# Layer 0 attention: row-maximum reduction interleaved with the head-1 sums one head-half at a time, with the unit schedule and the query prefetch moved

A Trainium2 kernel in raw Bass, reviewed for correctness before it was run.

## The reference

~~~python
import numpy as np
import jax
import jax.numpy as jnp
def _softmax(x, axis=-1):
    return jax.nn.softmax(x, axis=axis)
def _gelu(x):
    return jax.nn.gelu(x, approximate=True)
def _silu(x):
    return jax.nn.silu(x)
def _sigmoid(x):
    return jax.nn.sigmoid(x)
def _layernorm(x, axis=-1, eps=1e-05):
    m = jnp.mean(x, axis=axis, keepdims=True)
    v = jnp.var(x, axis=axis, keepdims=True)
    return (x - m) / jnp.sqrt(v + eps)
def _scatter_add(tgt, idx, src, axis=0):
    return tgt.at[idx].add(src)
def _segment_sum(src, seg, n):
    return jax.ops.segment_sum(src, seg, n)
kernel_name = 'mk_adj_preln_d2_adj_r2_454f95'
def setup_inputs(seed: int=0):
    np.random.seed(seed)
    _w = jnp.asarray
    def _rec_inputs():
        import jax
        import jax.numpy as jnp
        _gk = jax.random.key(seed)
        x = -0.0005207 + 1.001 * jax.random.normal(jax.random.fold_in(_gk, 1), (4096, 128), jnp.float32)
        _a = jax.random.bernoulli(jax.random.fold_in(_gk, 2), 0.000976562, (4096, 4096))
        _a = jnp.logical_or(_a, jnp.swapaxes(_a, -1, -2))
        _a = jnp.logical_or(_a, jnp.eye(4096, dtype=bool))
        adj = _a.astype(jnp.int32)
        return (x, adj)
    x, adj = _rec_inputs()
    def _L0_gnn_setup():
        import jax, jax.numpy as jnp
        import numpy as np
        SIZE_U = 2048
        SIZE_V = 2048
        N = SIZE_U + SIZE_V
        D_IN = 128
        QK_DIM = 128
        V_DIM = 128
        HEADS = 2
        DH = QK_DIM // HEADS
        DV = V_DIM // HEADS
        SCALE = DH ** (-0.5)
        NEG_INF = -9000000000000000.0
        key = jax.random.key(seed)
        ks = jax.random.split(key, 8)
        s = 1.0 / np.sqrt(D_IN)
        x = jax.random.normal(ks[0], (N, D_IN), jnp.float32)
        adj = jax.random.randint(ks[1], (N, N), 0, 2, jnp.int32)
        Wq = jax.random.normal(ks[2], (D_IN, QK_DIM), jnp.float32) * s
        Wk = jax.random.normal(ks[3], (D_IN, QK_DIM), jnp.float32) * s
        Wv = jax.random.normal(ks[4], (D_IN, V_DIM), jnp.float32) * s
        weightr = jax.random.normal(ks[5], (V_DIM, V_DIM), jnp.float32) * s
        weightd = jax.random.normal(ks[6], (V_DIM, V_DIM), jnp.float32) * s
        bias = jnp.zeros((V_DIM,), jnp.float32)
        return {'x': x, 'adj': adj, 'Wq': Wq, 'Wk': Wk, 'Wv': Wv, 'weightr': weightr, 'weightd': weightd, 'bias': bias}
    _L0_gnn_all = _L0_gnn_setup()
    _L0_gnn_in = {k: v for k, v in _L0_gnn_all.items() if k in ('Wq', 'Wk', 'Wv', 'weightr', 'weightd', 'bias')}
    del _L0_gnn_all
    def _L1_gnn_setup():
        import jax, jax.numpy as jnp
        import numpy as np
        N = 4096
        D_IN = 128
        D_OUT = 128
        ALPHA = 0.2
        key = jax.random.key(seed)
        k_x, k_adj, k_w, k_a1, k_a2 = jax.random.split(key, 5)
        xx = jax.random.normal(k_x, (N, D_IN), dtype=jnp.float32)
        adj_hat = jax.random.randint(k_adj, (N, N), 0, 2, dtype=jnp.int32)
        weight = jax.random.normal(k_w, (D_IN, D_OUT), dtype=jnp.float32) * (1.0 / np.sqrt(D_IN))
        weight_a1 = jax.random.normal(k_a1, (D_OUT, 1), dtype=jnp.float32) * (1.0 / np.sqrt(D_OUT))
        weight_a2 = jax.random.normal(k_a2, (D_OUT, 1), dtype=jnp.float32) * (1.0 / np.sqrt(D_OUT))
        return {'xx': xx, 'adj_hat': adj_hat, 'weight': weight, 'weight_a1': weight_a1, 'weight_a2': weight_a2}
    _L1_gnn_all = _L1_gnn_setup()
    _L1_gnn_in = {k: v for k, v in _L1_gnn_all.items() if k in ('weight', 'weight_a1', 'weight_a2')}
    del _L1_gnn_all
    return {'x': x, 'adj': adj, 'L0_gnn_Wq': _L0_gnn_in['Wq'], 'L0_gnn_Wk': _L0_gnn_in['Wk'], 'L0_gnn_Wv': _L0_gnn_in['Wv'], 'L0_gnn_weightr': _L0_gnn_in['weightr'], 'L0_gnn_weightd': _L0_gnn_in['weightd'], 'L0_gnn_bias': _L0_gnn_in['bias'], 'L1_gnn_weight': _L1_gnn_in['weight'], 'L1_gnn_weight_a1': _L1_gnn_in['weight_a1'], 'L1_gnn_weight_a2': _L1_gnn_in['weight_a2']}
def reference(x, adj, L0_gnn_Wq, L0_gnn_Wk, L0_gnn_Wv, L0_gnn_weightr, L0_gnn_weightd, L0_gnn_bias, L1_gnn_weight, L1_gnn_weight_a1, L1_gnn_weight_a2):
    import jax
    import jax.numpy as jnp
    def _L0_gnn_ref(x, adj, Wq, Wk, Wv, weightr, weightd, bias):
        import jax, jax.numpy as jnp
        import numpy as np
        SIZE_U = 2048
        SIZE_V = 2048
        N = SIZE_U + SIZE_V
        D_IN = 128
        QK_DIM = 128
        V_DIM = 128
        HEADS = 2
        DH = QK_DIM // HEADS
        DV = V_DIM // HEADS
        SCALE = DH ** (-0.5)
        NEG_INF = -9000000000000000.0
        q = (x @ Wq).reshape(N, HEADS, DH)
        k = (x @ Wk).reshape(N, HEADS, DH)
        v = (x @ Wv).reshape(N, HEADS, DV)
        scores = jnp.einsum('nhd,mhd->hnm', q * SCALE, k)
        scores = jnp.where(adj[None, :, :] > 0, scores, NEG_INF)
        attn = jax.nn.softmax(scores, axis=-1)
        sat = jnp.einsum('hnm,mhd->nhd', attn, v).reshape(N, V_DIM)
        out = jnp.concatenate([sat[:SIZE_U] @ weightr, sat[SIZE_U:] @ weightd], axis=0)
        out = out + bias
        return jax.nn.leaky_relu(out, negative_slope=0.01)
    def _L1_gnn_ref(xx, adj_hat, weight, weight_a1, weight_a2):
        import jax, jax.numpy as jnp
        import numpy as np
        N = 4096
        D_IN = 128
        D_OUT = 128
        ALPHA = 0.2
        h = jnp.matmul(xx, weight)
        f_1 = jnp.matmul(h, weight_a1)
        f_2 = jnp.matmul(h, weight_a2)
        e = jax.nn.leaky_relu(f_1 + f_2.T, negative_slope=ALPHA)
        masked = jnp.where(adj_hat > 0, e, -jnp.inf)
        attention = jax.nn.softmax(masked, axis=-1)
        h_prime = jnp.matmul(attention, h)
        return h_prime
    h = jnp.maximum(_layernorm(x, axis=-1), 0.0)
    x = x + _L0_gnn_ref(h, adj, L0_gnn_Wq, L0_gnn_Wk, L0_gnn_Wv, L0_gnn_weightr, L0_gnn_weightd, L0_gnn_bias)
    h = jnp.maximum(_layernorm(x, axis=-1), 0.0)
    x = x + _L1_gnn_ref(h, adj, L1_gnn_weight, L1_gnn_weight_a1, L1_gnn_weight_a2)
    return x
_drawn_inputs = setup_inputs
def setup_inputs(seed=0):
    import zlib
    import numpy as np
    out = dict(_drawn_inputs(seed))
    spreads = {'L0_gnn_bias': (0.0, 0.1)}
    factors = {'L1_gnn_weight_a1': 3.012}
    for name, (base, spread) in spreads.items():
        noise = np.random.default_rng([zlib.crc32(name.encode()), seed]).standard_normal(out[name].shape)
        drawn = base * np.exp(spread * noise) if base else spread * noise
        out[name] = jnp.asarray(drawn.astype(out[name].dtype))
    for name, factor in factors.items():
        out[name] = (out[name] * factor).astype(out[name].dtype)
    return out
~~~

## The kernel before

This version passed the check below.

Parts that the change does not touch are left out, as marked.

~~~python
from contextlib import ExitStack
import concourse.bass as bass
from concourse import mybir
from concourse.alu_op_type import AluOpType as ALU
F32 = mybir.dt.float32
F32R = mybir.dt.float32r
BF16 = mybir.dt.bfloat16
I32 = mybir.dt.int32
ACT = mybir.ActivationFunctionType
AX = mybir.AxisListType
P = 128
N = 4096
D = 128
HEADS = 2
DH = D // HEADS
CH = 512
NCH = N // CH
NT = N // P
TPC = CH // P
GROUPS = N // CH
UNITS = TPC * GROUPS
STAGES = 4
EPS = 1e-5
MASKED = -float(2 ** 53)
SCALE = float(DH) ** -0.5
SLOPE0 = 0.01
SLOPE1 = 0.2
LOWEST = -3.0e38
FIRST_UNIT, LAST_UNIT = 4, 28
FIRST_TOP, LAST_TOP = 3, 25
AHEAD = 3
def spread(count, first, last, m):
    return [v for v in range(count) if first + v * (last - first + 1) // count == m]
def halves_at(m):
    return spread(HEADS * UNITS, FIRST_UNIT, LAST_UNIT, m)
def tops_at(m):
    return spread(UNITS, FIRST_TOP, LAST_TOP, m)
def need(engine, semaphore, value):
    if not isinstance(value, int) or value > 0:
        engine.wait_ge(semaphore, value)
def over_chunks(body):
    def run(engine):
        body(0, 0)
        with engine.Fori(0, (NCH - 2) // 2) as i:
            body(i * 2 + 1, 1)
            body(i * 2 + 2, 0)
        body(NCH - 1, (NCH - 1) % 2)
    return run
def build(nc, x, adj, wq, wk, wv, wo, bias, w1, a12, out):
    q_dram = nc.dram_tensor("q_scaled", (D, N), F32, kind="Internal").ap()
    f1_dram = nc.dram_tensor("f1", (NT, P), F32, kind="Internal").ap()
    x1_dram = nc.dram_tensor("x1", (P, NT, D), F32, kind="Internal").ap()
    mask_dram = nc.dram_tensor("mask", (NCH, P, TPC, N), BF16, kind="Internal").ap()
    with ExitStack() as keep:
        def sb(name, shape, dt, ctx=keep):
            return ctx.enter_context(nc.sbuf_tensor(name, shape, dt))
# ... lines 57 to 69 left out
        shared["nodes_ready"] = keep.enter_context(nc.semaphore("nodes_ready"))
# ... lines 71 to 74 left out
def aggregate(nc, T, tiles):
    for t in tiles:
        last = nc.vector.bn_aggr(T["moments"][:, t, :], T["stats"][:, t, :])
    return last
def norm_factors(nc, dve, T, tiles, part, chain, sqrt_done, var_ready):
    some = slice(tiles[0], tiles[-1] + 1)
# ... lines 81 to 89 left out
def chained(dve, semaphore):
    count = [0]
    def chain(instruction):
        count[0] += 1
        instruction.then_inc(semaphore, 1)
        dve.wait_ge(semaphore, count[0])
    return chain
def layer0(nc, ctx, T, x, adj, wq, wk, wv, wo, bias, q_dram, mask_dram, x1_dram):
    def sb(name, shape, dt):
        return ctx.enter_context(nc.sbuf_tensor(name, shape, dt))
    def sem(name):
        return ctx.enter_context(nc.semaphore("l0_" + name))
# ... lines 102 to 114 left out
    row_max = sb("row_max", [P, HEADS, TPC, GROUPS], F32)
    pause = sb("pause", [P, 1], F32)
    top = sb("top", [P, HEADS * TPC], F32)
    neg_max = sb("neg_max", [P, HEADS * TPC, DH + 1], F32R)
# ... lines 119 to 131 left out
    scores = [ctx.enter_context(nc.psum_tensor(f"scores{b}", [P, HEADS, CH], F32)) for b in range(2)]
    rough = ctx.enter_context(nc.psum_tensor("rough", [P, HEADS, CH], F32))
    weighted = ctx.enter_context(nc.psum_tensor("weighted", [P, CH], F32))
    misc = ctx.enter_context(nc.psum_tensor("misc", [P, CH], F32))
    rough_banks = [rough[:, 0, :], rough[:, 1, :], misc[:]]
    ps_t = weighted
    ps_k = [scores[0][:, 0, :], scores[0][:, 1, :]]
# ... lines 139 to 148 left out
    adj_loaded = [sem(f"adj{s}") for s in range(STAGES)]
    mask_done, mask_stored = sem("mask"), sem("mask_stored")
    pool_converted, dve_converted = sem("pool_converted"), sem("dve_converted")
    rough_done, rough_read = sem("rough"), sem("rough_read")
    max_done, max_turned, max_row = sem("max"), sem("max_turned"), sem("max_row")
    scores_done, exp_done, pv_done = sem("scores"), sem("exp"), sem("pv")
# ... lines 155 to 161 left out
    NORM_PARTS = [range(2 * TPC), range(2 * TPC, NT)]
    LAG = 2
    PER_GROUP = TPC * HEADS
    NEPI = 5
    with nc.Block() as block:
        @block.sync
        def _(sp):
# ... lines 169 to 171 left out
            sp.dma_start(bias_all[:], bias.partition_broadcast(P)).then_inc(b_loaded, 16)
            def load_adjacency(c, units=range(UNITS)):
                for u in units:
                    g, j = u // TPC, u % TPC
                    if not (isinstance(c, int) and c == 0):
                        sp.wait_ge(mask_done, c * UNITS + (u - STAGES + 1))
                    elif j < TPC - 1:
                        need(sp, pool_converted, (g - 1) * (TPC - 1) + (j + 1))
                    else:
                        need(sp, dve_converted, g)
                    rows = adj_t[bass.ds(c * TPC + j, 1), :, g * CH:(g + 1) * CH]
                    sp.dma_start(staged[:, u % STAGES, :],
                                 rows.rearrange("o p m -> (o p) m")).then_inc(adj_loaded[u % STAGES], 16)
            def load_q(c):
                need(sp, q_low_done, c * HEADS)
                for h in range(HEADS):
                    for twice in range(2):
                        sp.dma_start(q_raw[twice * DH:(twice + 1) * DH, h, :],
                                     q_dram[h * DH:(h + 1) * DH, bass.ts(c, CH)]).then_inc(q_raw_loaded, 16)
            load_adjacency(0, range(2 * STAGES))
            sp.wait_ge(q_stored, 16)
            load_q(0)
            load_adjacency(0, range(2 * STAGES, UNITS))
            sp.wait_ge(q_stored, 16 * NCH)
            def chunk(c, par):
                sp.wait_ge(mask_done, (c + 1) * UNITS)
                sp.dma_start(mask_dram[bass.ds(c, 1)].rearrange("o p t m -> (o p) t m"),
                             mask[:, par]).then_inc(mask_stored, 16)
                if not isinstance(c, int) or c + 1 < NCH:
                    load_q(c + 1)
                    load_adjacency(c + 1)
                elif c == NCH - 1:
                    sp.wait_ge(scores_done, c * NT)
                    sp.wait_ge(x1_stored, (NCH - 2) * 16)
                    before = (NCH - 2) * CH
                    sp.dma_start(nodes1[:, 0:before], x1_dram.rearrange("p t d -> p (t d)")[:, 0:before]
                                 ).then_inc(T["nodes_ready"], 16)
                if not isinstance(c, int) or c > 0:
                    store_x1(c - 1)
                load_x(c)
            def store_x1(e):
                sp.wait_ge(epilogue, (e + 2) * NEPI)
                sp.dma_start(x1_dram[:, bass.ds(e * TPC, TPC), :],
                             y[:].rearrange("p (t d) -> p t d", t=TPC)).then_inc(x1_stored, 16)
                if isinstance(e, int) and e >= NCH - 2:
                    sp.dma_start(nodes1[:, e * CH:(e + 1) * CH], y[:]).then_inc(T["nodes_ready"], 16)
            def load_x(e):
                need(sp, x1_stored, e * 16)
                sp.dma_start(x_rows[:].rearrange("p (t d) -> p t d", t=TPC),
                             x_t[:, bass.ds(e * TPC, TPC), :]).then_inc(x_rows_loaded, 16)
                sp.dma_start(w_now[:], wo[bass.ds(e // (NCH // 2), 1)]
                             .rearrange("o d e -> (o d) e")).then_inc(x_rows_loaded, 16)
            over_chunks(chunk)(sp)
# ... lines 225 to 228 left out
        def _(pool):
# ... lines 230 to 248 left out
            def chunk(c, par):
                for m in range(NT):
                    pool.wait_ge(exp_done, c * NT + (m + 1))
                    if m == 0:
                        need(pool, den_done, c)
                        nc.gpsimd.tensor_tensor(sums[:, 0, :], probs[:, 0, 0, :],
                                                ones[:, 0:1].broadcast_to([P, CH]), ALU.mult).then_inc(sum_done[0], 1)
                    else:
                        pool.wait_ge(sum_done[0], c * NT + m)
                        nc.gpsimd.tensor_tensor(sums[:, 0, :], sums[:, 0, :], probs[:, m % 2, 0, :],
# ... lines 259 to 261 left out
        def _(act):
# ... lines 263 to 305 left out
            def max_rows(c, par):
                act.wait_ge(max_turned, c + 1)
                for h in range(HEADS):
                    nc.scalar.activation(q_low[h][DH:DH + 1, par, :], rough[DH:DH + 1, h, :],
                                         ACT.Copy).then_inc(max_row, 1)
            max_rows(0, 0)
            def chunk(c, par):
                first = isinstance(c, int) and c == 0
                more = not isinstance(c, int) or c + 1 < NCH
                for m in range(NT):
                    s = c * NT + m
                    act.wait_ge(scores_done, s + 1)
                    need(act, pv_done, s - 1)
                    need(act, sum_done[0], s - 1)
                    need(act, sum_done[1], s - 1)
                    nc.scalar.activation(probs[:, m % 2], scores[m % 2][:], ACT.Exp).then_inc(exp_done, 1)
                    if m == 0 and not first:
                        act.wait_ge(pv_done, c * NT)
                        nc.scalar.activation(attended[:], weighted[:], ACT.Copy).then_inc(attended_done, 1)
                    if more and m == 1:
                        round_q(c + 1, 1 - par)
                    if more and m == NT - 2:
                        max_rows(c + 1, 1 - par)
            over_chunks(chunk)(act)
            act.wait_ge(pv_done, NCH * NT)
            nc.scalar.activation(attended[:], weighted[:], ACT.Copy).then_inc(attended_done, 1)
        @block.vector
        def _(dve):
            chain = chained(dve, norm_chain)
            nc.vector.memset(ones[:], 1.0).then_inc(consts, 1)
            nc.vector.memset(neg_max[:].bitcast(F32), 0.0).then_inc(consts, 1)
            def norm(part):
                tiles = NORM_PARTS[part]
                for t in tiles:
                    if t % TPC == 0:
                        dve.wait_ge(x_loaded[t // TPC], 16)
                    last = nc.vector.bn_stats(T["stats"][:, t, :], nodes[:, t, :])
                last.then_inc(stats_done, 1)
                dve.wait_ge(stats_done, 2 * part + 1)
                aggregate(nc, T, tiles).then_inc(stats_done, 1)
                dve.wait_ge(stats_done, 2 * part + 2)
                norm_factors(nc, dve, T, tiles, part, chain, sqrt_done, var_ready)
            def centre(k):
                need(dve, turned, k - 1)
                for j in range(TPC):
                    t = k * TPC + j
                    last = nc.vector.tensor_scalar(centred[:, k % 2, j * P:(j + 1) * P], nodes[:, t, :],
                                                   T["moments"][:, t, 0:1], T["rstd"][:, t:t + 1],
                                                   ALU.subtract, ALU.mult)
                last.then_inc(centred_ready, 1)
            def convert(c, par, u):
                if u == UNITS:
                    nc.vector.memset(pause[:], 0.0)
                    return
                g, j = u // TPC, u % TPC
                dve.wait_ge(adj_loaded[u % STAGES], (c * GROUPS + (g + 1)) * 16)
                nc.vector.tensor_scalar(mask[:, par, j, g * CH:(g + 1) * CH], staged[:, u % STAGES, :],
                                        0.0, MASKED, ALU.is_le, ALU.mult).then_inc(mask_done, 1)
            def top_of(c, par, u):
                g, j = u // TPC, u % TPC
                dve.wait_ge(mask_done, c * UNITS + (u + 1))
                dve.wait_ge(rough_done, (c * UNITS + (u + 1)) * HEADS)
                convert(c, par, u + 1)
                for h in range(HEADS):
                    bank = rough_banks[(HEADS * u + h) % 3]
                    nc.vector.tensor_tensor_reduce(
                        out=bank, in0=bank, in1=mask[:, par, j, g * CH:(g + 1) * CH],
                        scale=1.0, scalar=LOWEST, op0=ALU.add, op1=ALU.max,
                        accum_out=row_max[:, h, j, g:g + 1]).then_inc(rough_read, 1)
            def maxima(c):
                dve.wait_ge(rough_read, (c + 1) * UNITS * HEADS)
                nc.vector.tensor_reduce(top[:], row_max[:].rearrange("p h j g -> p (h j) g"), AX.X,
                                        ALU.max).then_inc(max_done, 1)
                dve.wait_ge(max_done, c * 2 + 1)
                nc.vector.tensor_scalar(neg_max[:, :, DH], top[:], -1.0, None,
                                        ALU.mult).then_inc(max_done, 1)
            def lower_q(c, par):
                for h in range(HEADS):
                    dve.wait_ge(q_high_done, c * HEADS + (h + 1))
                    nc.vector.tensor_tensor(q_low[h][0:DH, par, :], q_raw[0:DH, h, :],
                                            q_high[h][0:DH, par, :].bitcast(F32),
                                            ALU.subtract).then_inc(q_low_done, 1)
            def convert_first(g):
                j = TPC - 1
                dve.wait_ge(adj_loaded[j], (g + 1) * 16)
                nc.vector.tensor_scalar(mask[:, 0, j, g * CH:(g + 1) * CH], staged[:, j, :],
                                        0.0, MASKED, ALU.is_le, ALU.mult).then_inc(dve_converted, 1)
            def top_first(v):
                u, h = v // HEADS, v % HEADS
                g, j = u // TPC, u % TPC
                if j < TPC - 1:
                    dve.wait_ge(pool_converted, g * (TPC - 1) + (j + 1))
                else:
                    dve.wait_ge(dve_converted, g + 1)
                dve.wait_ge(rough_done, v + 1)
                bank = rough_banks[v % 3]
                nc.vector.tensor_tensor_reduce(
                    out=bank, in0=bank, in1=mask[:, 0, j, g * CH:(g + 1) * CH],
                    scale=1.0, scalar=LOWEST, op0=ALU.add, op1=ALU.max,
                    accum_out=row_max[:, h, j, g:g + 1]).then_inc(rough_read, 1)
# ... lines 406 to 409 left out
            for k in range(NCH + LAG):
                halves = list(range(max(k - LAG, 0) * PER_GROUP, max(k - LAG + 1, 0) * PER_GROUP))
                for v in halves[:2]:
                    top_first(v)
                for h in range(HEADS):
                    if k < NCH:
                        cols = slice(k * CH, (k + 1) * CH)
                        dve.wait_ge(k_high_done, HEADS * k + h + 1)
                        nc.vector.tensor_tensor(k_split[h][DH:P, cols], ps_k[h][DH:P, :],
                                                k_split[h][DH:P, cols].bitcast(F32),
                                                ALU.subtract).then_inc(k_done, 1)
                    for v in halves[2 + 2 * h:4 + 2 * h]:
                        top_first(v)
                if k + 2 < NCH:
                    centre(k + 2)
                if k < GROUPS:
                    convert_first(k)
                for v in halves[6:]:
                    top_first(v)
                if k == 1:
                    lower_q(0, 0)
            dve.wait_ge(pool_converted, GROUPS * (TPC - 1))
            dve.wait_ge(dve_converted, GROUPS)
            nc.vector.memset(pause[:], 0.0).then_inc(mask_done, UNITS)
            dve.wait_ge(consts, 2)
            maxima(0)
            nc.vector.memset(y_act[:], 0.0).then_inc(epilogue, NEPI)
            def sum_head1(c, m):
                dve.wait_ge(exp_done, c * NT + (m + 1))
                if m == 0:
                    need(dve, den_done, c)
                    nc.vector.tensor_copy(sums[:, 1, :], probs[:, 0, 1, :]).then_inc(sum_done[1], 1)
                else:
                    dve.wait_ge(sum_done[1], c * NT + m)
                    nc.vector.tensor_tensor(sums[:, 1, :], sums[:, 1, :], probs[:, m % 2, 1, :],
                                            ALU.add).then_inc(sum_done[1], 1)
            def finish(e):
# ... lines 447 to 452 left out
                for h in range(HEADS):
                    for j in range(TPC):
                        cols = slice(j * P, (j + 1) * P)
                        last = nc.vector.scalar_tensor_tensor(
                            y[:, cols], rough[:, h, cols], rden[:, h * TPC + j:h * TPC + j + 1],
                            y[:, cols] if h else bias_all[:], ALU.mult, ALU.add)
                    last.then_inc(epilogue, 1)
                    dve.wait_ge(epilogue, before + (2 + h))
                nc.vector.scalar_tensor_tensor(y_act[:], y[:], SLOPE0, y[:], ALU.mult,
                                               ALU.max).then_inc(epilogue, 1)
                dve.wait_ge(epilogue, before + 4)
                nc.vector.tensor_tensor(y[:], x_rows[:], y_act[:], ALU.add).then_inc(epilogue, 1)
                dve.wait_ge(epilogue, before + NEPI)
                for j in range(TPC):
                    last = nc.vector.bn_stats(row_stats[:, j, :], y[:, j * P:(j + 1) * P])
                last.then_inc(stats1_done, 1)
                dve.wait_ge(stats1_done, 2 * e + 1)
                nc.vector.tensor_scalar(T["stats"][:, bass.ds(e * TPC, TPC), :], row_stats[:], 1.0, None,
                                        ALU.mult).then_inc(stats1_done, 1)
            def chunk(c, par):
                first = isinstance(c, int) and c == 0
                more = not isinstance(c, int) or c + 1 < NCH
                for m in range(NT):
                    if m > 0:
                        sum_head1(c, m - 1)
                    if m == 2 and not first:
                        finish(c - 1)
                    if m == 3 and more:
                        need(dve, scores_done, c * NT)
                        lower_q(c + 1, 1 - par)
                    if more:
                        if m == FIRST_UNIT:
                            need(dve, mask_stored, c * 16)
                            convert(c + 1, 1 - par, 0)
                        for v in halves_at(m):
                            if v % HEADS == HEADS - 1:
                                top_of(c + 1, 1 - par, v // HEADS)
                        if m == LAST_UNIT + 1:
                            maxima(c + 1)
                    elif m == 8:
                        dve.wait_ge(stats1_done, 2 * (NCH - 1))
                        aggregate(nc, T, range(NT - TPC))
                sum_head1(c, NT - 1)
            over_chunks(chunk)(dve)
            finish(NCH - 1)
        @block.tensor
        def _(pe):
            pe.wait_ge(ident_made, 6)
            pe.wait_ge(consts, 2)
            pe.wait_ge(w_loaded, 16 * 6)
            pe.wait_ge(b_loaded, 16)
            def turn(k):
                pe.wait_ge(centred_ready, k + 1)
                need(pe, ht_ready, k)
                for j in range(TPC):
                    cols = slice(j * P, (j + 1) * P)
                    last = nc.tensor.transpose(ps_t[:, cols], centred[:, k % 2, cols], ident[:])
                last.then_inc(turned, 1)
            def rough_scores(c, par, v):
                u, h = v // HEADS, v % HEADS
                g, j = u // TPC, u % TPC
                if v >= 3:
                    pe.wait_ge(rough_read, c * UNITS * HEADS + (v - 2))
                nc.tensor.matmul(rough_banks[v % 3], q_high[h][:, par, j * P:(j + 1) * P],
                                 k_split[h][:, g * CH:(g + 1) * CH], start=True,
                                 stop=True).then_inc(rough_done, 1)
            def turn_maxima(c):
                pe.wait_ge(max_done, (c + 1) * 2)
                for h in range(HEADS):
                    for j in range(TPC):
                        last = nc.tensor.matmul(rough[0:DH + 1, h, j * P:(j + 1) * P],
                                                neg_max[:, h * TPC + j, :], ident_r[:], start=True,
                                                stop=True)
                last.then_inc(max_turned, 1)
            turn(0)
            for k in range(NCH + LAG):
                halves = list(range(max(k - LAG, 0) * PER_GROUP, max(k - LAG + 1, 0) * PER_GROUP))
                if k == LAG:
                    pe.wait_ge(q_high_done, HEADS)
                if k == NCH:
                    pe.wait_ge(k_done, HEADS * NCH)
                for v in halves[:2]:
                    rough_scores(0, 0, v)
                if k < NCH:
                    pe.wait_ge(ht_ready, k + 1)
                for h in range(HEADS):
                    if k < NCH:
                        need(pe, k_done, HEADS * (k - 1) + h + 1)
                        need(pe, k_one_done, HEADS * (k - 1) + h + 1)
                        nc.tensor.matmul(ps_k[h], w_k[:, h, :], ht[:, k % 2, :], start=True,
                                         stop=True).then_inc(projected, 1)
                    for v in halves[2 + h:3 + h]:
                        rough_scores(0, 0, v)
                if k + 1 < NCH:
                    turn(k + 1)
                for v in halves[4:5]:
                    rough_scores(0, 0, v)
                if k < NCH:
                    need(pe, q_done, k)
                    nc.tensor.matmul(ps_q, w_q[:], ht[:, k % 2, :], start=True, stop=True).then_inc(projected, 1)
                for v in halves[5:6]:
                    rough_scores(0, 0, v)
                if k < NCH:
                    need(pe, v_done, k)
                    for j in range(TPC):
                        cols = slice(j * P, (j + 1) * P)
                        last = nc.tensor.matmul(ps_v[:, cols], ht[:, k % 2, cols], w_v[:], start=True, stop=True)
                    last.then_inc(projected, 1)
                for v in halves[6:]:
                    rough_scores(0, 0, v)
            pe.wait_ge(k_one_done, HEADS * NCH)
            pe.wait_ge(v_done, NCH)
            turn_maxima(0)
            def score(c, par, m):
                s = c * NT + m
                keys = slice(m * P, (m + 1) * P)
                bank = scores[m % 2]
                if m == 0:
                    pe.wait_ge(q_high_done, (c + 1) * HEADS)
                need(pe, exp_done, s - 1)
                for h in range(HEADS):
                    nc.tensor.matmul(bank[:, h, :], k_split[h][:, keys], q_high[h][:, par, :],
                                     start=True, stop=False)
                if m == 0:
                    pe.wait_ge(mask_done, (c + 1) * UNITS)
                for j in range(TPC):
                    for h in range(HEADS):
                        nc.tensor.matmul(bank[:, h, j * P:(j + 1) * P], mask[:, par, j, keys], ident16[:],
                                         start=False, stop=False)
                if m == 0:
                    pe.wait_ge(q_low_done, (c + 1) * HEADS)
                    pe.wait_ge(max_row, (c + 1) * HEADS)
                for h in range(HEADS):
                    last = nc.tensor.matmul(bank[:, h, :], k_one[h][:, keys], q_low[h][:, par, :],
                                            start=False, stop=True)
                last.then_inc(scores_done, 1)
            def weigh(c, m):
# ... lines 590 to 595 left out
            def denominators(e):
# ... lines 597 to 599 left out
                for h in range(HEADS):
                    for j in range(TPC):
                        o = h * TPC + j
                        last = nc.tensor.matmul(misc[:, o:o + 1], sums[:, h, j * P:(j + 1) * P],
                                                ones[:, 0:1], start=True, stop=True)
                last.then_inc(den_done, 1)
            def project(e):
                pe.wait_ge(x_rows_loaded, (e + 1) * 32)
                for h in range(HEADS):
                    dims = slice(h * DH, (h + 1) * DH)
                    for j in range(TPC):
                        cols = slice(j * P, (j + 1) * P)
                        last = nc.tensor.matmul(rough[:, h, cols], attended[dims, cols],
                                                w_now[dims, :], start=True, stop=True)
                last.then_inc(out_done, 1)
            def chunk(c, par):
                first = isinstance(c, int) and c == 0
                more = not isinstance(c, int) or c + 1 < NCH
                for m in range(NT):
                    score(c, par, m)
                    if more:
                        if m == FIRST_UNIT:
                            pe.wait_ge(q_high_done, (c + 2) * HEADS)
                            if not first:
                                pe.wait_ge(epilogue, (c + 1) * NEPI)
                        if m == NT - 2:
                            turn_maxima(c + 1)
                        for v in halves_at(m)[:1]:
                            rough_scores(c + 1, 1 - par, v)
                    if m == 0 and not first:
                        weigh(c - 1, NT - 1)
                    if m == 1 and not first:
                        denominators(c - 1)
                        pe.wait_ge(attended_done, c)
                        project(c - 1)
                    if m > 0:
                        weigh(c, m - 1)
                    if more:
                        for v in halves_at(m)[1:]:
                            rough_scores(c + 1, 1 - par, v)
            over_chunks(chunk)(pe)
            weigh(NCH - 1, NT - 1)
            denominators(NCH - 1)
            pe.wait_ge(attended_done, NCH)
            project(NCH - 1)
def layer1(nc, ctx, T, w1, a12, mask_dram, x1_dram, f1_dram, out):
    def sb(name, shape, dt):
        return ctx.enter_context(nc.sbuf_tensor(name, shape, dt))
    def sem(name):
        return ctx.enter_context(nc.semaphore("l1_" + name))
# ... lines 650 to 656 left out
    RING = 4
# ... lines 658 to 672 left out
    row_max = sb("row_max1", [P, TPC, GROUPS], F32)
    tops = sb("tops", [P, 4, TPC], F32)
    shift = sb("shift", [P, TPC, 2], F32)
    shift_row = sb("shift_row", [P, 2, CH], F32R)
# ... lines 677 to 682 left out
    scores = [ctx.enter_context(nc.psum_tensor(f"e{b}", [P, CH], F32)) for b in range(RING)]
    weighted = ctx.enter_context(nc.psum_tensor("weighted1", [P, CH], F32))
    misc = ctx.enter_context(nc.psum_tensor("misc1", [P, CH], F32))
    rows = ctx.enter_context(nc.psum_tensor("rows", [P, CH], F32))
    ps_f = ctx.enter_context(nc.psum_tensor("ps_f", [P, CH], F32))
# ... lines 688 to 705 left out
    def mask_loads(c, par):
        return (c + (2 - par)) // 2 * 16
    NSH = 7
    NEPI = 2
    out_t = out.rearrange("(t p) d -> p t d", p=P)
    with nc.Block() as block:
        @block.sync
        def _(sp):
# ... lines 714 to 737 left out
            def chunk(c, par):
                first = isinstance(c, int) and c == 0
                more = not isinstance(c, int) or c + 1 < NCH
                if more:
                    if first:
                        sp.wait_ge(centred_ready, NCH)
                    load_mask(c + 1, 1 - par)
                    load_f1(c + 1, 1 - par)
                if not first:
                    store(c - 1)
                load_x1(c)
# ... lines 749 to 752 left out
        def _(pool):
            def chunk(c, par):
                for m in range(NT):
                    pool.wait_ge(exp_done, c * NT + (m + 1))
                    if m == 0:
                        need(pool, den_done, c)
                        nc.gpsimd.tensor_tensor(sums[:], probs[:, 0, :],
                                                ones[:, 0:1].broadcast_to([P, CH]), ALU.mult).then_inc(sum_done, 1)
                    else:
                        pool.wait_ge(sum_done, c * NT + m)
                        nc.gpsimd.tensor_tensor(sums[:], sums[:], probs[:, m % RING, :],
# ... lines 764 to 766 left out
        def _(act):
# ... lines 768 to 797 left out
            def chunk(c, par):
                first = isinstance(c, int) and c == 0
                more = not isinstance(c, int) or c + 1 < NCH
                for m in range(NT):
                    if m + AHEAD < NT:
                        relu_of(c, par, m + AHEAD)
                    elif more:
                        relu_of(c + 1, 1 - par, m + AHEAD - NT)
                    if more and m == LAST_TOP + 2:
                        copy_shift(c + 1, 1 - par)
                    exp_of(c, m)
                    if m == 0 and not first:
                        act.wait_ge(pv_done, c * NT)
                        nc.scalar.activation(attended[:], weighted[:], ACT.Copy).then_inc(attended_done, 1)
# ... lines 812 to 815 left out
        def _(dve):
# ... lines 817 to 836 left out
            def top_waits(c, par, units, first):
# ... lines 838 to 840 left out
                if units:
                    need(dve, top_done, c * UNITS + (first + len(units) - 4))
            def top_of(c, par, u, slot):
                j, g = u // GROUPS, u % GROUPS
                nc.vector.tensor_tensor_reduce(
# ... lines 846 to 852 left out
            for k in range(NCH):
# ... lines 854 to 862 left out
                if k > 0:
                    dve.wait_ge(all_done, k)
                    for j in range(TPC):
                        u = j * GROUPS + k - 1
                        top_waits(0, 0, [u], (k - 1) * TPC + j)
                        top_of(0, 0, u, (k - 1) * TPC + j)
            dve.wait_ge(f1_turned, 1)
            nc.vector.tensor_copy(f1_rows[:], rows[0:NT, 0:P]).then_inc(f1_ready, 1)
            dve.wait_ge(all_done, NCH)
            for j in range(TPC):
                u = j * GROUPS + GROUPS - 1
                top_waits(0, 0, [u], (GROUPS - 1) * TPC + j)
                top_of(0, 0, u, (GROUPS - 1) * TPC + j)
            dve.wait_ge(f_done, NCH)
            nc.vector.tensor_scalar(f2_relu[:], f_col[:, :, 1], 1.0 - SLOPE1, None, ALU.mult).then_inc(f_scaled, 1)
            nc.vector.tensor_scalar(f2_exp[:], f_col[:, :, 1], SLOPE1, None, ALU.mult).then_inc(f_scaled, 1)
            def shift_of(c):
# ... lines 880 to 884 left out
                f1 = f_col[:, bass.ds(c * TPC, TPC), 0]
                dve.wait_ge(top_done, (c + 1) * UNITS)
                step(nc.vector.tensor_reduce(tops[:, 0, :], row_max[:], AX.X, ALU.max))
                step(nc.vector.tensor_tensor(tops[:, 1, :], tops[:, 0, :], f1, ALU.add))
                step(nc.vector.scalar_tensor_tensor(tops[:, 2, :], tops[:, 1, :], SLOPE1, tops[:, 1, :],
                                                    ALU.mult, ALU.max))
                step(nc.vector.tensor_scalar(tops[:, 3, :], f1, SLOPE1, None, ALU.mult))
                step(nc.vector.tensor_tensor(tops[:, 0, :], tops[:, 3, :], tops[:, 2, :], ALU.subtract))
                step(nc.vector.tensor_copy(shift_high[:], tops[:, 0, :]))
                nc.vector.tensor_copy(shift[:, :, 0], shift_high[:].bitcast(F32))
                nc.vector.tensor_tensor(shift[:, :, 1], tops[:, 0, :], shift_high[:].bitcast(F32),
                                        ALU.subtract).then_inc(shift_done, 1)
            shift_of(0)
# ... lines 898 to 910 left out
            def chunk(c, par):
                first = isinstance(c, int) and c == 0
                more = not isinstance(c, int) or c + 1 < NCH
                for m in range(NT):
                    if m == 6 and not first:
                        finish(c - 1)
                    tops = tops_at(m) if more else []
                    dve.wait_ge(relu_done, c * NT + (m + 1))
                    dve.wait_ge(scores_done, c * NT + (m + 1))
                    top_waits(c + 1, 1 - par, tops, tops[0] if tops else 0)
                    need(dve, exp_done, c * NT + (m - RING + 1))
                    nc.vector.tensor_tensor(arg[:, m % RING, :], scores[m % RING][:], relu[:, m % RING, :],
                                            ALU.add).then_inc(arg_done, 1)
                    for u in tops:
                        top_of(c + 1, 1 - par, u, u)
                    if more and m == LAST_TOP + 1:
# ... lines 927 to 930 left out
        def _(pe):
            pe.wait_ge(w_loaded, 32)
            nc.tensor.transpose(rows[:, 0:P], w_h[:], ident[:]).then_inc(w_turned, 1)
            pe.wait_ge(w_copied, 1)
            nc.tensor.matmul(ps_f[:, 0:2], w_ht[:], a_col[:], start=True, stop=True).then_inc(w_turned, 1)
            pe.wait_ge(w_folded, 1)
            def turn(k):
# ... lines 938 to 944 left out
            for k in range(NCH):
# ... lines 946 to 959 left out
                nc.tensor.matmul(ps_f2[:], w_f2all[:], ht[:, k % 2, :], start=True,
                                 stop=True).then_inc(projected, 1)
            def turn_shift(c):
                pe.wait_ge(shift_done, (c + 1) * NSH)
# ... lines 964 to 1027 left out
def kernel(x, adj, L0_gnn_Wq, L0_gnn_Wk, L0_gnn_Wv, L0_gnn_weightr, L0_gnn_weightd, L0_gnn_bias,
# ... lines 1029 to 1040 left out
    args = [nc.dram_tensor(n, a.shape, mybir.dt.from_np(a.dtype), kind="ExternalInput").ap()
            for n, a in arrays.items()]
    out = nc.dram_tensor("out", (N, D), F32, kind="ExternalOutput").ap()
# ... lines 1044 to 1047 left out
~~~

## The change

The change smooths the Vector engine's work in the main loop of layer 0. Each row-maximum reduction is taken as soon as its own rough-score half is ready. The next mask conversion, the head-1 probability sum or a short filler is placed between the wait and the reduction. The units now spread over steps 4 to 29, and turning the maxima moves to step 31. The next chunk's queries are fetched before the mask store, so that rounding them never waits behind that store.

~~~diff
--- before.py
+++ after.py
@@ -25,9 +25,10 @@
 SCALE = float(DH) ** -0.5
 SLOPE0 = 0.01
 SLOPE1 = 0.2
 LOWEST = -3.0e38
-FIRST_UNIT, LAST_UNIT = 4, 28
+FIRST_UNIT, LAST_UNIT = 4, 29
+TURN = LAST_UNIT + 2
 FIRST_TOP, LAST_TOP = 3, 25
 AHEAD = 3
 def spread(count, first, last, m):
     return [v for v in range(count) if first + v * (last - first + 1) // count == m]
@@ -193,15 +194,17 @@
             load_q(0)
             load_adjacency(0, range(2 * STAGES, UNITS))
             sp.wait_ge(q_stored, 16 * NCH)
             def chunk(c, par):
+                more = not isinstance(c, int) or c + 1 < NCH
+                if more:
+                    load_q(c + 1)
                 sp.wait_ge(mask_done, (c + 1) * UNITS)
                 sp.dma_start(mask_dram[bass.ds(c, 1)].rearrange("o p t m -> (o p) t m"),
                              mask[:, par]).then_inc(mask_stored, 16)
-                if not isinstance(c, int) or c + 1 < NCH:
-                    load_q(c + 1)
+                if more:
                     load_adjacency(c + 1)
-                elif c == NCH - 1:
+                else:
                     sp.wait_ge(scores_done, c * NT)
                     sp.wait_ge(x1_stored, (NCH - 2) * 16)
                     before = (NCH - 2) * CH
                     sp.dma_start(nodes1[:, 0:before], x1_dram.rearrange("p t d -> p (t d)")[:, 0:before]
@@ -323,9 +326,9 @@
                         act.wait_ge(pv_done, c * NT)
                         nc.scalar.activation(attended[:], weighted[:], ACT.Copy).then_inc(attended_done, 1)
                     if more and m == 1:
                         round_q(c + 1, 1 - par)
-                    if more and m == NT - 2:
+                    if more and m == TURN:
                         max_rows(c + 1, 1 - par)
             over_chunks(chunk)(act)
             act.wait_ge(pv_done, NCH * NT)
             nc.scalar.activation(attended[:], weighted[:], ACT.Copy).then_inc(attended_done, 1)
@@ -353,26 +356,34 @@
                                                    T["moments"][:, t, 0:1], T["rstd"][:, t:t + 1],
                                                    ALU.subtract, ALU.mult)
                 last.then_inc(centred_ready, 1)
             def convert(c, par, u):
-                if u == UNITS:
-                    nc.vector.memset(pause[:], 0.0)
-                    return
                 g, j = u // TPC, u % TPC
                 dve.wait_ge(adj_loaded[u % STAGES], (c * GROUPS + (g + 1)) * 16)
                 nc.vector.tensor_scalar(mask[:, par, j, g * CH:(g + 1) * CH], staged[:, u % STAGES, :],
                                         0.0, MASKED, ALU.is_le, ALU.mult).then_inc(mask_done, 1)
-            def top_of(c, par, u):
-                g, j = u // TPC, u % TPC
-                dve.wait_ge(mask_done, c * UNITS + (u + 1))
-                dve.wait_ge(rough_done, (c * UNITS + (u + 1)) * HEADS)
-                convert(c, par, u + 1)
-                for h in range(HEADS):
-                    bank = rough_banks[(HEADS * u + h) % 3]
+            def tops(c, par, halves, m):
+                summed = m == 0
+                for v in halves:
+                    u, h = v // HEADS, v % HEADS
+                    g, j = u // TPC, u % TPC
+                    if h == 0:
+                        dve.wait_ge(mask_done, c * UNITS + (u + 1))
+                    dve.wait_ge(rough_done, c * UNITS * HEADS + (v + 1))
+                    if h == 0 and u + 1 < UNITS:
+                        convert(c, par, u + 1)
+                    elif not summed:
+                        sum_head1(c - 1, m - 1)
+                        summed = True
+                    else:
+                        nc.vector.memset(pause[:], 0.0)
+                    bank = rough_banks[v % 3]
                     nc.vector.tensor_tensor_reduce(
                         out=bank, in0=bank, in1=mask[:, par, j, g * CH:(g + 1) * CH],
                         scale=1.0, scalar=LOWEST, op0=ALU.add, op1=ALU.max,
                         accum_out=row_max[:, h, j, g:g + 1]).then_inc(rough_read, 1)
+                if not summed:
+                    sum_head1(c - 1, m - 1)
             def maxima(c):
                 dve.wait_ge(rough_read, (c + 1) * UNITS * HEADS)
                 nc.vector.tensor_reduce(top[:], row_max[:].rearrange("p h j g -> p (h j) g"), AX.X,
                                         ALU.max).then_inc(max_done, 1)
@@ -472,9 +483,10 @@
             def chunk(c, par):
                 first = isinstance(c, int) and c == 0
                 more = not isinstance(c, int) or c + 1 < NCH
                 for m in range(NT):
-                    if m > 0:
+                    halves = halves_at(m) if more else []
+                    if m > 0 and not halves:
                         sum_head1(c, m - 1)
                     if m == 2 and not first:
                         finish(c - 1)
                     if m == 3 and more:
@@ -483,11 +495,10 @@
                     if more:
                         if m == FIRST_UNIT:
                             need(dve, mask_stored, c * 16)
                             convert(c + 1, 1 - par, 0)
-                        for v in halves_at(m):
-                            if v % HEADS == HEADS - 1:
-                                top_of(c + 1, 1 - par, v // HEADS)
+                        if halves:
+                            tops(c + 1, 1 - par, halves, m)
                         if m == LAST_UNIT + 1:
                             maxima(c + 1)
                     elif m == 8:
                         dve.wait_ge(stats1_done, 2 * (NCH - 1))
@@ -621,9 +632,9 @@
                         if m == FIRST_UNIT:
                             pe.wait_ge(q_high_done, (c + 2) * HEADS)
                             if not first:
                                 pe.wait_ge(epilogue, (c + 1) * NEPI)
-                        if m == NT - 2:
+                        if m == TURN:
                             turn_maxima(c + 1)
                         for v in halves_at(m)[:1]:
                             rough_scores(c + 1, 1 - par, v)
                     if m == 0 and not first:
~~~

## The check

The check is the build for the chip, then a run in the instruction-level simulator with its race detector on. The run must end, and the outputs must be finite and agree with the reference within bounds. The ways it can end:

A. it passes
B. a data race: two accesses to the same memory (SBUF, PSUM or DRAM) that nothing orders, a PSUM bank conflict among them
C. a semaphore race: a wait that different increments can meet, or an increment or clear that is not ordered with a wait and can change what the wait sees
D. deadlock or hang: instructions wait on each other for ever, whether the build finds the cycle, the simulator stops, or the run times out
E. NaN or inf turns up in an output or on the way
F. wrong values: finite, but they differ from the reference by more than the check allows
G. a read of memory that was never written or still holds another tile's data, or an access out of bounds
H. the build refuses the kernel: no space, an operand or instruction that the hardware rules do not allow, or a check of the builder such as low-precision accumulation
I. the chip stops the program with an error

## The review, before the run

**Schedule.** `halves_at` is now `4 + v*26//64`. It gives m=4:{0,1,2}, 5:{3,4}, 6:{5,6,7}, 7:{8,9}, and so on to 29:{62,63}. All 64 halves appear, and no step from 4 to 29 is empty. `TURN` is 31, still inside `range(NT)`. `maxima(c+1)` runs at step 30, so the order last half, maxima, turn is kept.

**Head-1 sums.** `sum_head1` must run once per step m>0. Steps 1–3, 30 and 31 take `if m > 0 and not halves`. Steps 4–29 take it inside `tops`, either through `elif not summed` or the trailing `if not summed`. `tops(c + 1, ...)` calls `sum_head1(c - 1, m - 1)`, which is the current chunk again. The last chunk has empty `halves` throughout. The count stays at 32 per chunk, and the `sum_done[1]` self-wait still orders each read-modify-write.

**Deadlock between PE, ACT and DVE (least trusted).** DVE can now wait for a rough half before doing sum m-1.
- PE issues its later halves of step m after `weigh(c, m - 1)`, which depends on exp m-1.
- Exp m-1 needs `sum_done[1]` at m-2, meaning sums 0..m-3. DVE finished those before step m.
- `score(c, m)` needs only exp m-2.
- `rough_scores` for half v needs `rough_read` at v-2. With at most three halves per step, the third needs half v0-1, read in the previous step.
- No wait points back into the current DVE step.

**Rough banks.** Three banks rotate by `v % 3`. PE waits for the read of half v-3, and DVE waits `rough_done` at `c*64 + v + 1`; both counts are per half and produced in order. Halves 0–2 carry no `rough_read` wait. They are covered by `epilogue` at (c+1)*5. In chunk 0 they are covered by `max_done` and `max_row`.

**Mask.** `mask_done` is waited at h==0 only. The h==1 half of that unit may fall in a later step, but it follows on the same engine. Units 1..31 are converted at h==0 of the preceding unit, and unit 0 at `FIRST_UNIT`, so 32 increments remain. `convert(c+1, ..., 0)` now precedes sum 3. PE's use of the old mask buffer is still closed by `need(dve, scores_done, c * NT)` at m==3, and the store by `mask_stored`.

**Filler.** `pause` is written at v=7, 17, 27, ..., 59 and 63. The closest pair, 59 and 63, is separated by the `mask_done` wait on `convert(31)`, which was issued after the first write. Nothing reads `pause`.

**Maxima turn.** PE at step 31 waits `max_done`. DVE reaches `maxima` at step 30 after sum 29, needing only exp 29. ACT runs `max_rows` after exp 31, which needs `weigh(29)` and sum 29, both earlier. `score(c+1, 0)` waits `max_row` before `project` overwrites `rough`.

**Query prefetch.** `load_q(c+1)` now precedes the `mask_done` wait. It still waits `q_low_done` at (c+1)*2. That means `lower_q(c)` has read `q_raw`; it waited `q_high_done`, so the ACT rounding is finished too. All of `q_dram` is stored before the loop by `q_stored` at 16*NCH. `lower_q(c)` runs in chunk c-1, so SP cannot block on its own later work. Only one set of four loads is in flight, so `q_raw_loaded` cannot mix chunks. `round_q` itself is not shown, which leaves a little doubt.

**Mask store order.** The store of c still precedes `load_adjacency(c+1)`, and the `mask_stored` counts are unchanged. `else` equals the old `elif c == NCH - 1`, because `more` is false only there.

**Names and numerics.** `sum_head1` is defined after `tops` but before any call. The operands, sum order and PSUM shapes are those of the passing version. `row_max` still gets every (h, j, g) column written before `maxima` reads it.

Chances: A 91%, B 3%, C 1%, D 2%, E 0.5%, F 1%, G 0.5%, H 0.7%, I 0.3%.

Forecast: A

## The result

The version passed the check.

## An earlier try

An earlier version of this change failed with a data race:

~~~text
RaceCondition: Single-core race (core 0)
WRITE(pause) without proper synchronization with prior op WRITE(pause) which is DVE instruction #458, but this WRITE is only synchronized with DVE instructions through #457.
Prior Instruction I-3130 : DVE Memset wait:S[l0_rough]>=126 out=[dt.float32@pause_set:[[1, 128], [1, 1]]] mode=Const constant=0 
Current Instruction I-3139 : DVE Memset wait:S[l0_rough]>=128 out=[dt.float32@pause_set:[[1, 128], [1, 1]]] mode=Const constant=0 
~~~

From that version to this one:

~~~diff
--- before.py
+++ after.py
@@ -20,19 +20,19 @@
 GROUPS = N // CH
 UNITS = TPC * GROUPS
 STAGES = 4
 EPS = 1e-5
 MASKED = -float(2 ** 53)
 SCALE = float(DH) ** -0.5
 SLOPE0 = 0.01
 SLOPE1 = 0.2
 LOWEST = -3.0e38
-FIRST_UNIT, LAST_UNIT = 4, 28
+FIRST_UNIT, LAST_UNIT = 4, 29
 TURN = LAST_UNIT + 2
 FIRST_TOP, LAST_TOP = 3, 25
 AHEAD = 3
 def spread(count, first, last, m):
     return [v for v in range(count) if first + v * (last - first + 1) // count == m]
 def halves_at(m):
     return spread(HEADS * UNITS, FIRST_UNIT, LAST_UNIT, m)
 def tops_at(m):
     return spread(UNITS, FIRST_TOP, LAST_TOP, m)
~~~

## Which parts matter

Each of these was run through the same check:

- the change without its part at lines 327 to 359 (from `if more and m == NT - 2:`) of the kernel before: passed the check

## Why

**The filler writes are the place that decided the matter.** `nc.vector.memset(pause[:], 0.0)` runs whenever a half has neither a conversion nor the step's sum to place before it. All fillers write one tile. The detector wants two such writes ordered by a semaphore even though both are on the Vector engine.

The ordering comes through the PE. `rough_scores` for half v waits `rough_read` at `c * UNITS * HEADS + (v - 2)`, so half v-3 has been reduced. The Vector engine's wait on `rough_done` for half v therefore proves its own work up to the reduction of v-3. A filler stands just before its own reduction, so two fillers at least three halves apart are ordered by this alone.

**With `LAST_UNIT` 28** the map is `4 + v*25//64`. Step 27 holds {59, 60, 61} and step 28 holds {62, 63}.
- Half 59 takes the sum, 60 takes `convert` of unit 31, and 61 takes a filler.
- Half 62 belongs to unit 31, so `u + 1 < UNITS` is false and it takes the sum. Half 63 takes a filler.

The gap is two. The tool's waits of 126 and 128 are 64+62 and 64+64, which are halves 61 and 63 with c=1. Half 63's wait proves the reduction of half 60 and nothing later. That fits #457, with the filler next at #458. The other waits do not help: `mask_done` for unit 31 covers a conversion issued before the first filler, and the sum's wait covers the sum at half 59.

**With `LAST_UNIT` 29** the map is `4 + v*26//64`. The fillers fall at halves 7, 17, 27, 39, 49, 59 and 63, so the smallest gap is four. Half 63's wait proves the reduction of 60, which follows the filler at 59. The `mask_done` wait at half 62 is a second edge, since `convert` of unit 31 is issued at half 60. The start-up filler carries `.then_inc(mask_done, UNITS)`, and the Vector engine's first `mask_done` wait in the loop, at 33, needs that increment.

**The turn of the maxima.** `TURN` becomes 31. DVE runs `maxima` at step 30 after sum 29, which needs exp 29. On the PE, `turn_maxima` stands at step 31 after `score(31)`, which also needs only exp 29. ACT's wait on `max_turned` comes later, after exp 31.

The run that kept ACT's call at `NT - 2` passed too. There ACT waits after exp 30, and the PE reaches the turn without exp 30, so no cycle forms. ACT's move is not needed to pass the check. The same run kept the `u == UNITS` branch in `convert`, which the new caller never reaches. A `LAST_UNIT` of 30 would put `TURN` at 32, outside `range(NT)`. The turn would be skipped and the next chunk's `max_row` wait could not be met (not run).

**Sums.** In every chunk but the last, steps 4 to 29 all have halves and take the sum inside `tops`; in the last chunk they take it directly. Steps 1 to 3, 30 and 31 take it directly, and the last follows the loop. That is 32 increments per chunk, as `c * NT + m` expects.

**Query prefetch.** `load_q(c + 1)` moved ahead of the `mask_done` wait but keeps `need(sp, q_low_done, c * HEADS)` inside it. The old `q_raw` has been read by then.

**Not settled.** Only one value of `LAST_UNIT` besides the final one was tried. The prefetch and the sums were not taken out separately. No run shows what the filler gains, or whether the kernel works without it.

## On a chip

The pass says nothing about speed or real timing. The PSUM page of the Trainium skill says that two engines on one bank and quadrant at once raise an error rather than stall, so on a chip the rough banks rest on the waits in the code, among them `rough_done`, `rough_read`, `epilogue`, `max_turned` and `max_row`. No printed line reads `pause`, so as far as the code shown goes the order of its writes cannot change an output.

## The review in hindsight

The forecast was right, and the filler paragraph decided it: "The closest pair, 59 and 63, is separated by the `mask_done` wait on `convert(31)`". It listed the positions from the new map and found an edge issued after the first write. The earlier try failed at exactly this spot, with the pair at halves 61 and 63.

Two real weaknesses remain. The paragraph gave an edge for the closest pair only and none for the others, two of whose positions (39 and 49) stand behind an ellipsis. The general rule, that `rough_done` for half v proves the reduction of half v-3, would have closed them all and shown how thin the margin is: a gap of two fails. It also skipped the start-up write of `pause`.

The label "least trusted" went to the deadlock between PE, ACT and DVE. The evidence points to the filler, whose ordering depends on the value of `LAST_UNIT`. The checks of sum counts, the turn and the prefetch agree with the run.

## What to carry to other kernels

When a schedule constant decides where instructions fall, list the positions for the actual value and check every neighbouring pair, the closest first. A dummy write to a shared scratch tile counts as a write: the race detector refused two unordered ones on the same engine. For each pair on the Vector engine, find a wait that proves the first write itself or work issued after it. A wait on something issued before it does not help, as the `mask_done` wait in the earlier try shows.
